# A change to a kernel

A Trainium2 kernel in Tile for eight cores. Each change is traced through the code before it is run; then its result is given, and at the end why.

## The inputs

From the reference program:

~~~python
kernel_name = 'mk_seq_postln_d1_jaxref_r8_859f54'
~~~

The reference program's inputs, by name, type and shape, before any split over the cores:

~~~text
L0_attn_x: bfloat16 [1, 2048, 128]
L0_attn_Wqkv: bfloat16 [1536, 128]
L0_attn_Wo: bfloat16 [128, 512]
L0_ffn_ln_g: bfloat16 [128]
L0_ffn_ln_b: bfloat16 [128]
L0_ffn_aw1: bfloat16 [128, 512]
L0_ffn_ab1: bfloat16 [512]
L0_ffn_aw2: bfloat16 [512, 128]
L0_ffn_ab2: bfloat16 [128]
L0_ffn_gate_w: bfloat16 [128, 6]
L0_ffn_gate_b: bfloat16 [6]
L0_ffn_ew1: bfloat16 [6, 128, 256]
L0_ffn_eb1: bfloat16 [6, 256]
L0_ffn_ew2: bfloat16 [6, 256, 128]
L0_ffn_eb2: bfloat16 [6, 128]
L0_ffn_gens: bfloat16 [4, 128, 128]
L0_ffn_gc_w: bfloat16 [256, 1]
L0_ffn_gc_b: bfloat16 [1]
~~~

## The kernel

This version passes the check below.

~~~python
import numpy as np
import ml_dtypes
from concourse import mybir
import concourse.bass as bass
from concourse.masks import make_identity
BF = mybir.dt.bfloat16
F32 = mybir.dt.float32
F32R = mybir.dt.float32r
I32 = mybir.dt.int32
U32 = mybir.dt.uint32
AF = mybir.ActivationFunctionType
OP = mybir.AluOpType
AX = mybir.AxisListType
ET = mybir.EngineType
T = 2048
D = 128
HD = 64
NEG = -1.0e30
EPS = 1e-5
SAFE = 70.0
LIM = 16.0 * SAFE
EPS2 = EPS * EPS / (1.0 + EPS)
KX = float(np.sqrt(128.0 / (1.0 + EPS)))
K1 = float(np.sqrt(128.0))
B_H = 0
B_AB = 2048
B_EX = 2200
B_EPS = 2976
B_G = 2980
B_W = 3008
CW = 648
def input_shard_spec():
    return {
        "L0_attn_Wqkv": (("core_a", "core_b", "hbm"), None),
        "L0_ffn_gens": (("core_a", "core_b"), None, None),
    }
def _tables():
    bf = ml_dtypes.bfloat16
    pos = np.arange(T, dtype=np.float32)[:, None]
    div = np.exp(np.arange(0, HD, 2, dtype=np.float32) * np.float32(-np.log(10000.0) / HD)).astype(np.float32)
    ang = (pos * div).astype(np.float32)
    pe = np.stack([np.sin(ang), np.cos(ang)], axis=-1).reshape(T, HD)
    pet = np.concatenate([pe.T, pe.T], axis=0)
    c = np.zeros((128, CW), np.float32)
    c[:, 0:128] = np.eye(128)
    s = np.arange(128)[:, None]
    t = np.arange(128)[None, :]
    c[:, 128:256] = np.where(t < s, 0.0, 1.0)
    c[:, 256:384] = np.eye(128) - 1.0 / 128.0
    c[:, 384:512] = np.where(t < s, NEG, 0.0)
    c[:64, 512:576] = 1.0
    c[64:, 576:640] = 1.0
    c[:, 640:648] = np.arange(8)[None, :]
    return np.concatenate([c, pet], axis=1).astype(bf)
def kernel(tc, ins, outs):
    nc = tc.nc
    P = 128
    x = ins["L0_attn_x"]
    out = outs[0]
    tab_d = nc.inline_tensor(_tables(), name="tab")
    pid = nc.sync.partition_id()
    groups = [list(range(8))]
    V = nc.vector
    stt = nc.vector.scalar_tensor_tensor
    mm = nc.tensor.matmul
    with (
        tc.sbuf_pool(name="sb", bufs=1) as sb,
        tc.sbuf_pool(name="wk", bufs=2) as wk,
        tc.sbuf_pool(name="pp", bufs=12) as ppool,
        tc.psum_pool(name="psS", bufs=2) as psS,
        tc.psum_pool(name="psO", bufs=2) as psO,
        tc.psum_pool(name="psM", bufs=2) as psM,
    ):
        with tc.manual_schedule(engines={ET.PE, ET.DVE, ET.Activation, ET.SP, ET.Pool}):
            wT = sb.tile([P, 320], BF, name="wT")
            xT = sb.tile([P, T], BF, name="xT")
            cst = sb.tile([P, CW + T], BF, name="cst")
            pet = cst[:, CW : CW + T]
            wq = sb.tile([96, 2, P], BF, name="wq")
            nc.sync.dma_start_transpose(out=xT[:, 0:512], in_=x[0, 0:512, :])
            nc.scalar.dma_start(out=wq[:], in_=ins["L0_attn_Wqkv"][:, :].rearrange("(n p) e -> p n e", p=96))
            nc.scalar.dma_start(out=pet[:, 0:512], in_=tab_d[:, CW : CW + 512])
            nc.sync.dma_start_transpose(out=xT[:, 512:1024], in_=x[0, 512:1024, :])
            nc.scalar.dma_start(out=pet[:, 512:1024], in_=tab_d[:, CW + 512 : CW + 1024])
            nc.sync.dma_start_transpose(out=xT[:, 1024:2048], in_=x[0, 1024:2048, :])
            nc.sync.dma_start(out=cst[:, 0:CW], in_=tab_d[:, 0:CW])
            nc.sync.dma_start(out=pet[:, 1024:2048], in_=tab_d[:, CW + 1024 : CW + 2048])
            nc.scalar.preload_act_table_set("exp_and_others")
            idt = sb.tile([P, P], BF, name="idt")
            make_identity(nc, idt[:])
            ident = idt[:]
            bz = sb.tile([P, B_W], BF, name="bz")
            nc.gpsimd.memset(bz[:], 0.0)
            nc.gpsimd.memset(bz[0:1, B_EPS : B_EPS + 1], float(np.sqrt(128.0 * EPS2)))
            nc.gpsimd.memset(bz[0:1, B_G : B_G + 8], NEG)
            spare = sb.tile([P, 12, 65], F32, name="spare")
            nc.gpsimd.memset(spare[:], 0.0)
            tri = cst[:, 128:256]
            cent = cst[:, 256:384]
            maskT = cst[:, 384:512]
            wz = sb.tile([P, 512], BF, name="wz")
            V.memset(wz[:], 0.0)
            selqk = sb.tile([P, P], BF, name="selqk")
            V.memset(selqk[:], 0.0)
            V.memset(selqk[0:64, 0:64], 1.0)
            V.memset(selqk[64:128, 64:128], 1.0)
            st_ = {}
            NSQ = 3
            def r32(name):
                return sb.tile([P, 256], F32R, name=name)
            gen = sb.tile([P, 256], BF, name="gen")
            nc.sync.dma_start(out=gen[:, 0:128], in_=ins["L0_ffn_gens"][0, :, :])
            nc.sync.dma_start_transpose(out=gen[:, 128:256], in_=ins["L0_ffn_gens"][0, :, :])
            B1 = r32("B1")
            nc.gpsimd.tensor_scalar(B1[:], gen[:], 1.0 / (1 << NSQ), None, OP.mult)
            idp = sb.tile([P, 256], F32, name="idp")
            nc.gpsimd.tensor_copy(idp[:, 0:128], ident)
            nc.gpsimd.tensor_copy(idp[:, 128:256], ident)
            BI = sb.tile([P, 256], F32, name="BI")
            nc.gpsimd.tensor_tensor(BI[:], B1[:], idp[:], OP.add)
            P1 = sb.tile([P, 256], F32, name="P1")
            nc.gpsimd.tensor_scalar(P1[:], B1[:], 0.25, None, OP.mult)
            nc.gpsimd.tensor_tensor(P1[:], P1[:], idp[:], OP.add)
            st_.update(B1=B1, BI=BI, P1=P1)
            a2T = sb.tile([P, 512], BF, name="a2T")
            nc.sync.dma_start_transpose(out=a2T[:], in_=ins["L0_ffn_aw2"][:, :])
            e2T = sb.tile([P, 1536], BF, name="e2T")
            e2v = ins["L0_ffn_ew2"][:, :, :].rearrange("e h d -> (e h) d")
            nc.sync.dma_start_transpose(out=e2T[:, 0:1024], in_=e2v[0:1024, :])
            nc.sync.dma_start_transpose(out=e2T[:, 1024:1536], in_=e2v[1024:1536, :])
            lsum = sb.tile([P, P], F32, name="lsum")
            V.memset(lsum[:], 0.0)
            V.memset(lsum[0:1, :], 1.0)
            V.memset(lsum[64:65, :], 1.0)
            ones = sb.tile([P, P], BF, name="ones")
            V.memset(ones[:], 1.0)
            va = sb.tile([P, 16, HD + 1], BF, name="va")
            V.memset(va[:, :, HD : HD + 1], 1.0)
            nhalf = sb.tile([P, 2], F32, name="nhalf")
            V.memset(nhalf[:], -0.5)
            u2 = [sb.tile([P, 129], F32, name=f"u2{h}") for h in range(2)]
            for h in range(2):
                nc.gpsimd.memset(u2[h][:, 128:129], float(np.sqrt(128.0 * EPS)))
            one1 = sb.tile([P, 1], F32, name="one1")
            V.memset(one1[:], 1.0)
            keep = sb.tile([P, 1], F32, name="keep")
            V.memset(keep[:], 1.0)
            pz = psM.tile([P, 512], F32, name="m")
            for _ in range(6):
                mm(pz[:], lhsT=wz[:, 0:128], rhs=wz[:], start=True, stop=True)
            pw = psS.tile([P, 2, 512], F32, name="s")[:, 0, :]
            for n in range(2):
                mm(pw[:, 96 * n : 96 * n + 96], lhsT=wq[:, n, :], rhs=ident[0:96, 0:96], start=True, stop=True)
            for _ in range(2):
                mm(pz[:], lhsT=wz[:, 0:128], rhs=wz[:], start=True, stop=True)
            V.tensor_copy(wT[:, 0:192], pw[:, 0:192])
            V.tensor_copy(wT[:, 192:256], wT[:, 64:128])
            V.tensor_copy(wT[:, 256:320], wT[:, 0:64])
            A = sb.tile([P, T], BF, name="A")
            B = sb.tile([P, T], BF, name="B")
            sq = sb.tile([P, T], BF, name="sq")
            nmx = sb.tile([P, 4], F32, name="nmx")
            run = sb.tile([P, 4], F32, name="run")
            sc = sb.tile([P, 3], F32, name="sc")
            flag = sb.tile([1, 1], I32, name="flag")
            pb_ = {}
            pa_ = {}
            def proj(c):
                cs = slice(512 * c, 512 * c + 512)
                a_ = psM.tile([P, 512], F32, name="m")[:]
                pa_[c] = a_
                mm(a_, lhsT=wT[:, 0:128], rhs=xT[:, cs], start=True, stop=False)
                mm(a_, lhsT=ident, rhs=pet[:, cs], start=False, stop=True)
            def projb(c):
                cs = slice(512 * c, 512 * c + 512)
                pb_[c] = psO.tile([P, 512], F32, name="o")
                mm(pb_[c][:], lhsT=wT[:, 192:320], rhs=xT[:, cs], start=True, stop=True)
            def aevac(c):
                cs = slice(512 * c, 512 * c + 512)
                if c < 2:
                    nc.scalar.activation(sq[:, cs], pa_[c], AF.Square)
                nc.scalar.activation(A[:, cs], pa_[c], AF.Identity)
            def badd(c):
                cs = slice(512 * c, 512 * c + 512)
                V.tensor_tensor(B[:, cs], pb_[c][:], pet[:, cs], OP.add)
            def swap(c):
                cs = slice(512 * c, 512 * c + 512)
                nc.sync.dma_start(out=B[0:64, cs], in_=A[64:128, cs])
                nc.sync.dma_start(out=B[64:128, cs], in_=A[0:64, cs])
            def square(c):
                cs = slice(512 * c, 512 * c + 512)
                V.tensor_tensor(sq[:, cs], A[:, cs], A[:, cs], OP.mult)
            pn_ = {}
            def bn(c):
                cs = slice(512 * c, 512 * c + 512)
                if c == 0:
                    pn = psS.tile([P, 2, 512], F32, name="s")[:, 0, :]
                else:
                    pn = psM.tile([P, 512], F32, name="m")[:]
                pn_[c] = pn
                mm(pn, lhsT=selqk[:], rhs=sq[:, cs], start=True, stop=True)
                V.tensor_reduce(nmx[:, c : c + 1], pn, AX.X, OP.max)
                if c > 0:
                    V.tensor_reduce(run[:, c : c + 1], nmx[:, 0 : c + 1], AX.X, OP.max)
            def bl(c):
                pn = pn_[c]
                src = nmx if c == 0 else run
                mm(pn[:, 0:1], lhsT=lsum[:], rhs=src[:, c : c + 1], start=True, stop=True)
                if c < 3:
                    V.tensor_scalar(sc[:, c : c + 1], pn[:, 0:1], LIM, 0.125, OP.is_le, OP.mult)
                else:
                    V.tensor_scalar(flag[:], pn[0:1, 0:1], LIM, None, OP.is_gt)
            pv_ = {}
            def v_mm(g):
                pv = psO.tile([P, 512], F32, name="o") if g == 0 else psM.tile([P, 512], F32, name="m")
                pv_[g] = pv
                for b in range(8):
                    bb = 8 * g + b
                    mm(pv[:, 64 * b : 64 * b + 64], lhsT=xT[:, 128 * bb : 128 * bb + 128], rhs=wT[:, 128:192], start=True, stop=True)
            def v_evac(g):
                src = pv_[g][:].rearrange("p (b d) -> p b d", d=64)
                dst = va[:, 8 * g : 8 * g + 8, 0:HD]
                V.tensor_copy(dst, src)
            an = [sb.tile([P, 8, HD], BF, name=f"an{h}") for h in range(2)]
            rcv = [sb.tile([P, 8, HD], BF, name=f"rcv{h}") for h in range(2)]
            def full(c):
                return [[(c, 2 * p, 0, 0), (c, 2 * p + 1, 0, 512)] for p in range(2 * c)]
            def diag(c):
                d = 4 * c
                return [(c, d, 0, 0), (c, d + 1, 1, 512), (c, d + 3, 3, 896)]
            po = {}
            stS = {}
            ptS = {}
            def qk(n_, piece):
                s_ = psS.tile([P, 2, 512], F32, name="s")
                sf = s_[:].rearrange("p a b -> p (a b)")
                for (c, sbk, off, pos) in piece:
                    n = 512 - 128 * off
                    h = pos // 512
                    k_ = (B if h == 0 else A)[64 * h : 64 * h + 64, 128 * sbk : 128 * sbk + 128]
                    q_ = (A if h == 0 else B)[64 * h : 64 * h + 64, 512 * c + 128 * off : 512 * c + 512]
                    mm(sf[:, pos : pos + n], lhsT=k_, rhs=q_, start=(pos % 512 == 0), stop=True, skip_group_check=True)
                for (c, sbk, off, pos) in piece:
                    if sbk >= 4 * c:
                        mm(sf[:, pos : pos + 128], lhsT=ident, rhs=maskT, start=False, stop=True, skip_group_check=True)
                stS[n_] = sf
            def ex(n_, piece, scale):
                tot = max(pos + 512 - 128 * off for (_, _, off, pos) in piece)
                pt = ppool.tile([P, 1024], BF, name="pt")
                nc.scalar.activation(pt[:, 0:tot], stS[n_][:, 0:tot], AF.Exp, scale=scale)
                ptS[n_] = pt
            def pv(n_, piece, chunk, last=False):
                first = chunk not in po
                if first:
                    po[chunk] = [psO.tile([P, 512], F32, name="o") for _ in range(2)]
                pt = ptS[n_]
                es = [e for e in piece if e[0] == chunk]
                for e in es:
                    (c, sbk, off, pos) = e
                    for tb in range(off, 4):
                        a = pos + 128 * (tb - off)
                        for h in range(2):
                            mm(
                                po[c][h][:, 65 * tb : 65 * tb + 65], lhsT=pt[64 * h : 64 * h + 64, a : a + 128],
                                rhs=va[64 * h : 64 * h + 64, sbk, :], start=first, stop=last and e is es[-1] and tb == 3, skip_group_check=True,
                            )
                        first = False
            def evac(c):
                p0, p1 = po[c]
                t1 = wk.tile([P, 260], F32, name="t1")
                if c < 1:
                    V.tensor_copy(t1[:], p1[:, 0:260])
                    V.tensor_tensor(t1[:], t1[:], p0[:, 0:260], OP.add)
                else:
                    stt(t1[:], p1[:, 0:260], keep[:], spare[:, 4 * c - 4 : 4 * c, :].rearrange("p a b -> p (a b)"), OP.mult, OP.add)
                    stt(t1[:], p0[:, 0:260], keep[:], t1[:], OP.mult, OP.add)
                yield
                tv = t1[:].rearrange("p (t d) -> p t d", d=65)
                rl = wk.tile([P, 4, 1], F32, name="rl")
                V.reciprocal(rl[:], tv[:, :, 64:65])
                V.tensor_tensor(an[c // 2][:, 4 * (c % 2) : 4 * (c % 2) + 4, :], tv[:, :, 0:64], rl[:].broadcast_to([P, 4, 64]), OP.mult)
            def exchange(h):
                with tc.collective(replica_groups=groups, shared_outs=[rcv[h][:]], sems=1) as cc:
                    (recv,) = cc.sems
                    cc.remote_dma_broadcast_einops(rcv[h][:], an[h][:], remote_sem=recv, rearrange="R p S f -> S p R f")
                    cc.wait_inc(recv, 16, acquire=[rcv[h][:]])
            lo, hi = slice(0, 128), slice(128, 256)
            def pair_mm(l0, r0, l1, r1):
                pe_ = psM.tile([P, 512], F32, name="m")
                mm(pe_[:, 0:128], lhsT=l0, rhs=r0, start=True, stop=True)
                mm(pe_[:, 128:256], lhsT=l1, rhs=r1, start=True, stop=True)
                return pe_[:, 0:256]
            def ex1():
                B1 = st_["B1"]
                B2 = r32("B2")
                V.tensor_copy(B2[:], pair_mm(B1[:, hi], B1[:, lo], B1[:, lo], B1[:, hi]))
                st_["B2"] = B2
            def ex2a():
                B1, B2, BI, P1 = st_["B1"], st_["B2"], st_["BI"], st_["P1"]
                B3 = r32("B3")
                V.tensor_copy(B3[:], pair_mm(B2[:, hi], B1[:, lo], B2[:, lo], B1[:, hi]))
                st_["B3"] = B3
            def ex2b():
                B2, B3, P1 = st_["B2"], st_["B3"], st_["P1"]
                Va = sb.tile([P, 256], F32, name="Va")
                stt(Va[:], B2[:], 1.0 / 20.0, P1[:], OP.mult, OP.add)
                Vt = r32("Vt")
                stt(Vt[:], B3[:], 1.0 / 120.0, Va[:], OP.mult, OP.add)
                st_["Vt"] = Vt
            def ex3():
                B2, BI = st_["B2"], st_["BI"]
                W = sb.tile([P, 256], F32, name="W")
                stt(W[:], B2[:], 0.5, BI[:], OP.mult, OP.add)
                st_["W"] = W
            def ex4():
                B3, Vt, W = st_["B3"], st_["Vt"], st_["W"]
                X = r32("X0")
                stt(X[:], pair_mm(B3[:, hi], Vt[:, lo], Vt[:, lo], B3[:, hi]), 1.0 / 6.0, W[:], OP.mult, OP.add)
                st_["X"] = X
            def exsq(i):
                X = st_["X"]
                X2 = r32(f"X{i}")
                V.tensor_copy(X2[:], pair_mm(X[:, hi], X[:, lo], X[:, lo], X[:, hi]))
                st_["X"] = X2
            it1 = [diag(0), [(0, 2, 2, 0)]] + full(1) + [diag(1), [(1, 6, 2, 0)]]
            it2 = full(2) + [diag(2), [(2, 10, 2, 0), (3, 14, 2, 256)]] + full(3) + [diag(3)]
            c1_ = [0, 0, 1, 1, 1, 1]
            def qk1(k):
                qk((1, k), it1[k])
            def ex1_(k):
                ex((1, k), it1[k], sc[:, c1_[k] : c1_[k] + 1])
            def pv1(k):
                pv((1, k), it1[k], c1_[k], last=k in (1, 5))
            def qk2(k):
                qk((2, k), it2[k])
            def ex2_(k):
                ex((2, k), it2[k], sc[:, 2:3] if k < 4 else 0.125)
            def pv2(k, c=None):
                c = (2 if k < 6 else 3) if c is None else c
                pv((2, k), it2[k], c, last=(k == 5 and c == 2) or k == 12)
            proj(0)
            aevac(0)
            projb(0)
            badd(0)
            proj(1)
            aevac(1)
            bn(0)
            projb(1)
            qk1(0)
            bl(0)
            badd(1)
            proj(2)
            ex1_(0)
            aevac(2)
            swap(2)
            bn(1)
            qk1(1)
            v_mm(0)
            ex1_(1)
            qk1(2)
            bl(1)
            ex1_(2)
            proj(3)
            aevac(3)
            swap(3)
            square(2)
            v_evac(0)
            qk1(3)
            ex1_(3)
            bn(2)
            pv1(0)
            square(3)
            qk1(4)
            ex1_(4)
            pv1(1)
            bl(2)
            qk1(5)
            list(evac(0))
            bn(3)
            ex1()
            ex1_(5)
            qk2(0)
            ex2_(0)
            qk2(1)
            ex2_(1)
            pv1(2)
            pv1(3)
            ex2a()
            qk2(2)
            ex2_(2)
            bl(3)
            ex2b()
            ex3()
            pv1(4)
            qk2(3)
            ex2_(3)
            pv1(5)
            wo = sb.tile([P, 512], BF, name="wo")
            nc.sync.dma_start(out=wo[:], in_=ins["L0_attn_Wo"][:, :])
            xTo = sb.tile([P, 2, P], BF, name="xTo")
            for h in range(2):
                nc.sync.dma_start(out=xTo[:, h, :], in_=xT[:, bass.ds(pid * 128 + h * 1024, 128)])
            rows = sb.tile([16, P], BF, name="rows")
            nc.sync.dma_start(out=rows[0:6, :], in_=ins["L0_ffn_eb2"][:, :])
            nc.sync.dma_start(out=rows[6:7, :], in_=ins["L0_ffn_ab2"][:].rearrange("(o f) -> o f", o=1))
            nc.sync.dma_start(out=rows[7:8, :], in_=ins["L0_ffn_ln_g"][:].rearrange("(o f) -> o f", o=1))
            nc.sync.dma_start(out=rows[8:9, :], in_=ins["L0_ffn_ln_b"][:].rearrange("(o f) -> o f", o=1))
            nc.sync.dma_start(out=rows[9:11, :], in_=ins["L0_ffn_gc_w"][:, :].rearrange("(o f) q -> o (f q)", o=2))
            aw1 = sb.tile([P, 512], BF, name="aw1")
            nc.sync.dma_start(out=aw1[:], in_=ins["L0_ffn_aw1"][:, :])
            ew1 = sb.tile([P, 6, 256], BF, name="ew1")
            nc.sync.dma_start(out=ew1[:], in_=ins["L0_ffn_ew1"][:, :, :].rearrange("e d h -> d e h"))
            gw = sb.tile([P, 8], BF, name="gw")
            V.memset(gw[:], 0.0)
            nc.sync.dma_start(out=gw[:, 0:6], in_=ins["L0_ffn_gate_w"][:, :])
            nc.sync.dma_start(out=bz[0:1, 0:512], in_=ins["L0_ffn_ab1"][:].rearrange("(o f) -> o f", o=1))
            nc.sync.dma_start(out=bz[0:1, 512:2048], in_=ins["L0_ffn_eb1"][:, :].rearrange("(o e) h -> o (e h)", o=1))
            nc.sync.dma_start(out=bz[0:1, B_G : B_G + 6], in_=ins["L0_ffn_gate_b"][:].rearrange("(o f) -> o f", o=1))
            gcb = sb.tile([1, 1], BF, name="gcb")
            nc.sync.dma_start(out=gcb[:], in_=ins["L0_ffn_gc_b"][:].rearrange("(o f) -> o f", o=1))
            rv = nc.values_load(flag[0:1, 0:1], engines=[ET.PE, ET.DVE, ET.Activation, ET.Pool, ET.SP])
            with tc.If(rv != 0):
                smt = sb.tile([P, T], F32, name="smt")
                nc.gpsimd.iota(smt[:], pattern=[[1, T]], base=0, channel_multiplier=-1, allow_small_or_imprecise_dtypes=True)
                res = sb.tile([P, 16, 65], F32, name="res")
                V.memset(res[:], 1.0)
                lim = sb.tile([P, 1], F32, name="lim")
                V.memset(lim[:], 0.0)
                qb = sb.tile([HD, P], BF, name="qb")
                sm = sb.tile([P, T], F32, name="sm")
                sx = sb.tile([P, T], BF, name="sx")
                pT = sb.tile([P, 16, P], BF, name="pT")
                sv = sb.tile([P, 8], F32, name="sv")
                with tc.For_i(0, 16, iteration_sync="reg_based") as b:
                    V.tensor_copy(qb[:], A[0:HD, bass.ds(b * 128, 128)])
                    V.tensor_scalar(sm[:], smt[:], lim[:], NEG, OP.is_gt, OP.mult)
                    for g in range(4):
                        sp_ = psM.tile([P, 512], F32, name="m")
                        mm(sp_[:], lhsT=qb[:], rhs=B[0:HD, 512 * g : 512 * g + 512], start=True, stop=True)
                        V.tensor_tensor(sm[:, 512 * g : 512 * g + 512], sm[:, 512 * g : 512 * g + 512], sp_[:], OP.add)
                    V.tensor_reduce(sv[:, 0:1], sm[:], AX.X, OP.max)
                    V.tensor_scalar(sv[:, 1:2], sv[:, 0:1], -0.125, None, OP.mult)
                    nc.scalar.activation(sx[:], sm[:], AF.Exp, bias=sv[:, 1:2], scale=0.125)
                    for g in range(4):
                        tp = psM.tile([P, 512], F32, name="m")
                        for j in range(4):
                            mm(tp[:, 128 * j : 128 * j + 128], lhsT=sx[:, 512 * g + 128 * j : 512 * g + 128 * j + 128], rhs=ident, start=True, stop=True)
                        V.tensor_copy(pT[:, 4 * g : 4 * g + 4, :].rearrange("p a b -> p (a b)"), tp[:])
                    ro = psM.tile([P, 512], F32, name="m")
                    for k in range(16):
                        mm(ro[:, 0:65], lhsT=pT[:, k, :], rhs=va[:, k, :], start=(k == 0), stop=(k == 15))
                    V.reciprocal(sv[:, 2:3], ro[:, 64:65])
                    V.tensor_scalar(res[:, bass.ds(b, 1), 0:64].rearrange("p o d -> p (o d)"), ro[:, 0:64], sv[:, 2:3], None, OP.mult)
                    V.tensor_scalar(lim[:], lim[:], 128.0, None, OP.add)
                V.tensor_copy(an[0][:, 0:4, :], res[:, 0:4, 0:64])
                V.tensor_copy(spare[:], res[:, 4:16, :])
                V.memset(keep[:], 0.0)
                nc.gpsimd.memset(A[0:64, 1536:2048], 0.0)
                nc.gpsimd.memset(B[64:128, 1536:2048], 0.0)
            list(evac(1))
            exchange(0)
            def prep_small():
                pc = psM.tile([P, 512], F32, name="m")
                mm(pc[:, 0:11], lhsT=rows[0:11, :], rhs=ident[0:11, 0:11], start=True, stop=True)
                colf = sb.tile([P, 16], F32, name="colf")
                V.tensor_copy(colf[:, 0:11], pc[:, 0:11])
                colb = sb.tile([P, 16], BF, name="colb")
                V.tensor_copy(colb[:, 0:11], pc[:, 0:11])
                gk = sb.tile([P, 1], F32, name="gk")
                V.tensor_scalar(gk[:], pc[:, 7:8], KX, None, OP.mult)
                ca = sb.tile([P, 130], BF, name="ca")
                nc.gpsimd.tensor_scalar(ca[:, 0:128], cent, -0.5, None, OP.mult)
                nc.gpsimd.tensor_scalar(ca[:, 128:129], colb[:, 9:10], 0.5, None, OP.mult)
                cb = sb.tile([P, 130], F32R, name="cb")
                nc.gpsimd.tensor_copy(cb[:, 0:128], cent)
                nc.gpsimd.tensor_copy(cb[:, 128:129], colf[:, 10:11])
                nc.gpsimd.tensor_copy(cb[:, 129:130], colf[:, 10:11])
                iota = sb.tile([P, 8], F32, name="iota")
                nc.gpsimd.tensor_copy(iota[:], cst[:, 640:648])
                st_.update(colf=colf, colb=colb, gk=gk, ca=ca, cb=cb, iota=iota)
            woT = sb.tile([P, 4, P], BF, name="woT")
            def prep_wo():
                ps = psM.tile([P, 512], F32, name="m")
                for j in range(4):
                    mm(ps[:, 128 * j : 128 * j + 128], lhsT=wo[:, 128 * j : 128 * j + 128], rhs=cent, start=True, stop=True)
                V.tensor_copy(woT[:].rearrange("p a b -> p (a b)"), ps[:])
            eall = sb.tile([P, 8, 256], BF, name="eall")
            def exlast():
                X = st_["X"]
                eb = sb.tile([P, 256], BF, name="eb")
                V.tensor_copy(eb[:], pair_mm(X[:, hi], X[:, lo], X[:, lo], X[:, hi]))
                with tc.collective(replica_groups=groups, shared_outs=[eall[:]], sems=1) as cc:
                    (recv,) = cc.sems
                    cc.remote_dma_broadcast_einops(eall[:], eb[:], remote_sem=recv, repeat="R p f -> S p R f")
                    cc.wait_inc(recv, 16, acquire=[eall[:]])
            RC = sb.tile([P, 129], BF, name="RC")
            def exR1():
                E = [eall[:, 2 * i, 0:128] for i in range(4)]
                ETr = [eall[:, 2 * i, 128:256] for i in range(4)]
                pr1 = psM.tile([P, 512], F32, name="m")
                mm(pr1[:, 0:128], lhsT=ETr[2], rhs=E[3], start=True, stop=True)
                mm(pr1[:, 128:256], lhsT=E[1], rhs=ETr[0], start=True, stop=True)
                r1 = r32("r1")
                V.tensor_copy(r1[:], pr1[:, 0:256])
                st_["r1"] = r1
            def exR2():
                r1 = st_["r1"]
                pr2 = psM.tile([P, 512], F32, name="m")
                mm(pr2[:, 0:128], lhsT=r1[:, 0:128], rhs=r1[:, 128:256], start=True, stop=True)
                RT = sb.tile([P, 128], F32R, name="RT")
                nc.scalar.activation(RT[:], pr2[:, 0:128], AF.Identity)
                st_["RT"] = RT
            def exR3():
                pr3 = psM.tile([P, 512], F32, name="m")
                mm(pr3[:, 0:130], lhsT=st_["RT"][:], rhs=st_["cb"][:], start=True, stop=True)
                nc.scalar.activation(RC[:], pr3[:, 0:129], AF.Identity, scale=0.25)
            w2 = sb.tile([P, 16, 129], BF, name="w2")
            def prep_a2(g):
                ps = psM.tile([P, 512], F32, name="m")
                for j in range(2):
                    k = 2 * g + j
                    mm(ps[:, 129 * j : 129 * j + 129], lhsT=a2T[:, 128 * k : 128 * k + 128], rhs=st_["ca"][:, 0:129], start=True, stop=True)
                if g == 1:
                    mm(ps[0:1, 260:389], lhsT=st_["colb"][:, 6:7], rhs=st_["ca"][:, 0:129], start=True, stop=True)
                V.tensor_copy(w2[:, 2 * g : 2 * g + 2, :].rearrange("p a b -> p (a b)"), ps[:, 0:258])
                if g == 1:
                    V.tensor_copy(bz[0:1, B_AB : B_AB + 128], ps[0:1, 260:388])
                    stt(bz[0:1, B_AB + 128 : B_AB + 129], gcb[:], 0.5, ps[0:1, 388:389], OP.mult, OP.add)
            def prep_e2(g):
                ps = (psM if g % 2 else psO).tile([P, 512], F32, name="m" if g % 2 else "o")
                for j in range(3):
                    k = 3 * g + j
                    mm(ps[:, 129 * j : 129 * j + 129], lhsT=e2T[:, 128 * k : 128 * k + 128], rhs=RC[:], start=True, stop=True)
                dst = w2[:, 4 + 3 * g : 7 + 3 * g, :].rearrange("p a b -> p (a b)")
                if g % 2 == 0:
                    nc.scalar.activation(dst, ps[:, 0:387], AF.Identity)
                else:
                    V.tensor_copy(dst, ps[:, 0:387])
            er = sb.tile([6, 129], BF, name="er")
            sel = sb.tile([6, 6, P], BF, name="sel")
            nc.gpsimd.tensor_copy(sel[:], idt[0:6, 0:6].rearrange("p (e o) -> p e o", o=1).broadcast_to([6, 6, P]))
            def prep_eb():
                ps = psM.tile([P, 512], F32, name="m")
                mm(ps[0:6, 0:129], lhsT=st_["colb"][:, 0:6], rhs=RC[:], start=True, stop=True)
                V.tensor_copy(er[:], ps[0:6, 0:129])
            pre_ = {}
            def pre(h):
                if h == 0:
                    pa = psM.tile([P, 512], F32, name="m")[:]
                    qa = [pa[:, 0:256], pa[:, 256:512]]
                else:
                    tt_ = psS.tile([P, 2, 512], F32, name="s")
                    py = tt_[:, 1, :]
                    qa = [tt_[:, 0, 0:256], psM.tile([P, 512], F32, name="m")[:, 0:256]]
                def resid():
                    mm(py[:, 128:129], lhsT=ones[:], rhs=bz[:, B_EPS : B_EPS + 1], start=True, stop=False, skip_group_check=True)
                    mm(py[:, 0:128], lhsT=xTo[:, h, :], rhs=cent, start=False, stop=False, skip_group_check=True)
                if h == 1:
                    resid()
                rv_ = rcv[h][:].rearrange("p r f -> p (r f)")
                for j in range(4):
                    mm(qa[j // 2][:, 128 * (j % 2) : 128 * (j % 2) + 128], lhsT=rv_[:, 128 * j : 128 * j + 128], rhs=ident,
                       start=True, stop=True, skip_group_check=True)
                aTt = [wk.tile([P, 2, P], BF, name=f"aT{j}") for j in range(2)]
                if h == 0:
                    V.tensor_copy(aTt[0][:].rearrange("p a b -> p (a b)"), qa[0])
                    V.tensor_copy(aTt[1][:].rearrange("p a b -> p (a b)"), qa[1])
                else:
                    V.tensor_copy(aTt[0][:].rearrange("p a b -> p (a b)"), qa[0])
                    nc.scalar.activation(aTt[1][:].rearrange("p a b -> p (a b)"), qa[1], AF.Identity)
                yield
                if h == 0:
                    py = psM.tile([P, 512], F32, name="m")[:]
                    resid()
                for j in range(4):
                    mm(py[:, 0:128], lhsT=aTt[j // 2][:, j % 2, :], rhs=woT[:, j, :], start=False, stop=(j == 3), skip_group_check=True)
                ss = wk.tile([P, 4], F32, name="ss")
                jk = wk.tile([P, 129], F32, name="jk")
                if h == 0:
                    yb = sb.tile([P, 129], F32, name="yb")
                    V.tensor_copy(yb[:], py[:, 0:129])
                    py = yb[:]
                    stt(jk[:], py, 1.0, py, OP.mult, OP.mult, accum_out=ss[:, 0:1])
                else:
                    nc.scalar.activation(jk[:], py[:, 0:129], AF.Square, accum_out=ss[:, 0:1])
                nc.gpsimd.tensor_tensor(ss[:, 1:2], ss[:, 0:1], nhalf[:, 0:1], OP.pow)
                nc.gpsimd.tensor_scalar(ss[:, 2:3], ss[:, 0:1], 128.0 * (EPS - EPS2), None, OP.add)
                nc.gpsimd.tensor_tensor(ss[:, 3:4], ss[:, 2:3], nhalf[:, 0:1], OP.pow)
                yield
                xh = wk.tile([P, P], BF, name="xh")
                nc.scalar.activation(xh[:], py[:, 0:128], AF.Identity, scale=ss[:, 1:2])
                yield
                px = psM.tile([P, 512], F32, name="m")[:, 0:128]
                mm(px, lhsT=xh[:], rhs=ident, start=True, stop=True, skip_group_check=True)
                xnT = wk.tile([P, P], BF, name="xnT")
                nc.scalar.activation(xnT[:], px, AF.Identity, scale=st_["gk"][:], bias=st_["colf"][:, 8:9])
                x1 = wk.tile([P, P], F32, name="x1")
                pre_[h] = (x1, xnT)
                yield
                V.tensor_scalar(x1[:], py[:, 0:128], ss[:, 3:4], 2.0 * K1, OP.mult, OP.mult)
            ob = [sb.tile([P, P], BF, name=f"ob{h}") for h in range(2)]
            oall = [sb.tile([P, 8, P], BF, name=f"oall{h}") for h in range(2)]
            pab_ = {}
            hid_ = {}
            ph_ = {}
            def ffn_fill(h, g, n=0):
                ph = psS.tile([P, 2, 512], F32, name="s")
                for _ in range(n):
                    mm(ph[:, 0, :], lhsT=wz[:, 0:128], rhs=wz[:], start=True, stop=True)
                for b in range(2):
                    for j in range(4):
                        k = 8 * g + 4 * b + j
                        mm(ph[:, b, 128 * j : 128 * j + 128], lhsT=bz[:, 128 * k : 128 * k + 128], rhs=ones[:], start=(j == 0), stop=False, skip_group_check=True)
                ph_[(h, g)] = ph
            def ffn_gate0(h):
                pab = psM.tile([P, 512], F32, name="m")
                pab_[h] = pab
                mm(pab[:, 0:129], lhsT=ones[:], rhs=bz[:, B_AB : B_AB + 129], start=True, stop=False, skip_group_check=True)
            pg_ = {}
            def ffn_gate1(h):
                pg = psM.tile([P, 512], F32, name="m")
                pg_[h] = pg
                mm(pg[:, 0:8], lhsT=ones[:], rhs=bz[:, B_G : B_G + 8], start=True, stop=False, skip_group_check=True)
                mm(pg[:, 0:8], lhsT=pre_[h][1][:], rhs=gw[:], start=False, stop=True, skip_group_check=True)
            def ffn_hid(h, g):
                xnT = pre_[h][1]
                if g == 0:
                    hid_[h] = wk.tile([P, 16, P], BF, name="hid")
                ph = ph_[(h, g)]
                for b in range(2):
                    for j in range(4):
                        k = 8 * g + 4 * b + j
                        if k < 4:
                            w_ = aw1[:, 128 * k : 128 * k + 128]
                        else:
                            w_ = ew1[:, (k - 4) // 2, 128 * ((k - 4) % 2) : 128 * ((k - 4) % 2) + 128]
                        mm(ph[:, b, 128 * j : 128 * j + 128], lhsT=w_, rhs=xnT[:], start=False, stop=(j == 3), skip_group_check=True)
                nc.scalar.activation(hid_[h][:, 8 * g : 8 * g + 8, :].rearrange("p a b -> p (a b)"), ph[:].rearrange("p a b -> p (a b)"), AF.Gelu)
            gt_ = {}
            def ffn_gate2(h):
                lg = pg_[h][:, 0:8]
                G = nc.gpsimd
                m8 = wk.tile([P, 8], F32, name="m8")
                V.max(m8[:], lg)
                ix = wk.tile([P, 8], U32, name="ix")
                V.max_index(ix[:], m8[:], lg)
                df = wk.tile([P, 1], F32, name="df")
                G.tensor_tensor(df[:], m8[:, 1:2], m8[:, 0:1], OP.subtract)
                ixf = wk.tile([P, 2], F32, name="ixf")
                G.tensor_copy(ixf[:], ix[:, 0:2])
                tA = wk.tile([P, 8], F32, name="tA")
                G.tensor_scalar(tA[:], st_["iota"][:], ixf[:, 0:1], None, OP.is_equal)
                tB = wk.tile([P, 8], F32, name="tB")
                G.tensor_scalar(tB[:], st_["iota"][:], ixf[:, 1:2], None, OP.is_equal)
                sA = wk.tile([P, 8], F32, name="sA")
                G.tensor_tensor(sA[:], tA[:], tB[:], OP.add)
                dA = wk.tile([P, 8], F32, name="dA")
                G.tensor_tensor(dA[:], tB[:], tA[:], OP.subtract)
                gt_[h] = (df, sA, dA)
            def ffn_gate3(h):
                df, sA, dA = gt_[h]
                th = wk.tile([P, 1], F32, name="th")
                nc.scalar.activation(th[:], df[:], AF.Tanh, scale=0.5)
                wv = wk.tile([P, 8], F32, name="wv")
                nc.gpsimd.tensor_scalar(wv[:], dA[:], th[:], None, OP.mult)
                nc.gpsimd.tensor_tensor(wv[:], wv[:], sA[:], OP.add)
                gt_[h] = wv
            acc_ = {}
            ua_ = {}
            def ffn_abelm(h):
                pab = pab_[h]
                for j in range(4):
                    mm(pab[:, 0:129], lhsT=hid_[h][:, j, :], rhs=w2[:, j, :], start=False, stop=(j == 3), skip_group_check=True)
            def ffn_abele(h):
                pab = pab_[h]
                acc = wk.tile([P, 129], F32, name="acc0")
                nc.scalar.activation(acc[:], pab[:, 0:129], AF.Identity)
                ua = wk.tile([P, P], F32, name="ua")
                nc.gpsimd.tensor_tensor(ua[:], pre_[h][0][:], acc[:, 0:128], OP.subtract)
                nc.gpsimd.tensor_tensor(ua[:], ua[:], acc[:, 0:128], OP.subtract)
                acc_[(h, 0)] = acc
                ua_[h] = ua
            pex_ = {}
            def ffn_ebias(h, g):
                pe_ = psM.tile([P, 512], F32, name="m") if g == 2 else psO.tile([P, 512], F32, name="o")
                pex_[(h, g)] = pe_
                for j in range(2):
                    mm(pe_[:, 129 * j : 129 * j + 129], lhsT=sel[:, 2 * g + j, :], rhs=er[:], start=(j == 0), stop=False, skip_group_check=True)
            def ffn_expm(h, g):
                ffn_ebias(h, g)
                pe_ = pex_[(h, g)]
                for j in range(2):
                    e = 2 * g + j
                    for k in range(2):
                        mm(pe_[:, 129 * j : 129 * j + 129], lhsT=hid_[h][:, 4 + 2 * e + k, :], rhs=w2[:, 4 + 2 * e + k, :], start=False, stop=(k == 1), skip_group_check=True)
            def ffn_expe(h, g):
                pe_ = pex_[(h, g)]
                for j in range(2):
                    e = 2 * g + j
                    a2 = wk.tile([P, 129], F32, name=f"acc{j}")
                    src = pe_[:, 129 * j : 129 * j + 129]
                    if e == 1:
                        nc.scalar.activation(a2[:], src, AF.Identity, scale=gt_[h][:, e : e + 1])
                    else:
                        stt(a2[:], src, gt_[h][:, e : e + 1], acc_[(h, j)][:], OP.mult, OP.add)
                    acc_[(h, j)] = a2
            def ffn_out(h):
                ua = ua_[h]
                a0, a1 = acc_[(h, 0)], acc_[(h, 1)]
                zt = wk.tile([P, 1], F32, name="zt")
                nc.scalar.activation(zt[:], a0[:, 128:129], AF.Tanh, bias=a1[:, 128:129])
                acc = wk.tile([P, 128], F32, name="accs")
                V.tensor_tensor(acc[:], a0[:, 0:128], a1[:, 0:128], OP.add)
                z1 = wk.tile([P, 1], F32, name="z1")
                nc.scalar.activation(z1[:], zt[:], AF.Identity, bias=one1[:])
                yield
                stt(u2[h][:, 0:128], acc[:, 0:128], z1[:], ua[:], OP.mult, OP.add)
                s2 = wk.tile([P, 2], F32, name="s2")
                jk = wk.tile([P, 129], F32, name="jk")
                if h == 0:
                    nc.scalar.activation(jk[:], u2[h][:], AF.Square, accum_out=s2[:, 0:1])
                else:
                    stt(jk[:], u2[h][:], 1.0, u2[h][:], OP.mult, OP.mult, accum_out=s2[:, 0:1])
                nc.gpsimd.tensor_tensor(s2[:, 1:2], s2[:, 0:1], nhalf[:, 0:1], OP.pow)
                yield
                V.tensor_scalar(ob[h][:], u2[h][:, 0:128], s2[:, 1:2], K1, OP.mult, OP.mult)
            def gather(h):
                with tc.collective(replica_groups=groups, shared_outs=[oall[h][:]], sems=1) as cc:
                    yield
                    (recv,) = cc.sems
                    cc.remote_dma_broadcast_einops(oall[h][:], ob[h][:], remote_sem=recv, repeat="R p f -> S p R f")
                    cc.wait_inc(recv, 16, acquire=[oall[h][:]])
                nc.sync.dma_start(out=out[0, 1024 * h : 1024 * h + 1024, :].rearrange("(r p) e -> p r e", p=P), in_=oall[h][:])
            pg0 = pre(0)
            nx = lambda g: next(g, None)
            q_ = lambda k: (qk2(k), ex2_(k))
            v_ = pv2
            q_(4)
            q_(5)
            ex4()
            v_(0)
            q_(6)
            v_mm(1)
            v_evac(1)
            exsq(1)
            q_(7)
            v_(1)
            q_(8)
            exsq(2)
            v_(2)
            v_(3)
            prep_small()
            q_(9)
            v_(4)
            exlast()
            v_(5, 2)
            ev2 = evac(2)
            next(ev2)
            q_(10)
            prep_wo()
            nx(pg0)
            q_(11)
            v_(5, 3)
            v_(6)
            q_(12)
            v_(7)
            nx(pg0)
            v_(8)
            v_(9)
            exR1()
            v_(10)
            list(ev2)
            v_(11)
            v_(12)
            list(evac(3))
            exchange(1)
            warm = wk.tile([P, 1], F32, name="warm")
            nc.scalar.activation(warm[:], keep[:], AF.Gelu)
            nx(pg0)
            exR2()
            nx(pg0)
            ffn_fill(0, 0)
            exR3()
            ffn_hid(0, 0)
            ffn_fill(0, 1)
            ffn_hid(0, 1)
            ffn_gate1(0)
            ffn_gate2(0)
            prep_a2(0)
            prep_e2(1)
            prep_e2(0)
            prep_a2(1)
            pg1 = pre(1)
            nx(pg1)
            prep_e2(2)
            ffn_gate3(0)
            prep_e2(3)
            nx(pg1)
            prep_eb()
            nx(pg0)
            ffn_fill(1, 0)
            ffn_gate0(0)
            ffn_abelm(0)
            ffn_expm(0, 0)
            nx(pg1)
            nx(pg1)
            nx(pg1)
            ffn_abele(0)
            ffn_fill(1, 1)
            ffn_expe(0, 0)
            ffn_gate1(1)
            ffn_gate2(1)
            ffn_hid(1, 0)
            ffn_gate3(1)
            ffn_hid(1, 1)
            ffn_expm(0, 1)
            ffn_expe(0, 1)
            ffn_expm(0, 2)
            ffn_expe(0, 2)
            o0 = ffn_out(0)
            nx(o0)
            ffn_gate0(1)
            ffn_abelm(1)
            ffn_abele(1)
            ffn_expm(1, 0)
            ffn_expe(1, 0)
            ga0 = gather(0)
            next(ga0)
            nx(o0)
            ffn_expm(1, 1)
            ffn_expe(1, 1)
            nx(o0)
            list(ga0)
            ga1 = gather(1)
            next(ga1)
            ffn_expm(1, 2)
            ffn_expe(1, 2)
            o1 = ffn_out(1)
            nx(o1)
            nx(o1)
            nx(o1)
            list(ga1)
~~~

## The check

Each version is built for the chip and then run in the instruction-level simulator with its race detector on. The run must end, and the outputs must be finite and agree with the reference within bounds. A version can fail by a data race, a semaphore race, a deadlock, NaN or inf, wrong values, a read of memory that it has not written, or a refusal by the build. The simulator fills memory that was never written with NaN and refuses most reads of bytes that still belong to an earlier tile. Tile gives a tile its slot at its first write; tiles of one tag take their slots in the order in which the code first writes them, while other ready work may be reordered; a deadlock over slots is found when the kernel is built. The race detector takes semaphore waits and drains, with what follows from them, as order. Queue order serves between TensorE's matmuls and transposes, except in the row-tile case below; on another engine it does not order a compute instruction's write after an earlier compute instruction's read, whatever the distance. It also counts as data races, when nothing orders them, two engines on one PSUM bank and 32-partition quadrant, reads included; two matmuls from different row tiles of one tiling mode into one bank and quadrant; and two Pool instructions in which different Q7 cores both read or both write the same 16 partitions, the cores being counted from each operand's start partition. A wait on an engine's compute instruction covers its earlier compute instructions. Most reads of SBUF or PSUM bytes last written under another tensor's name are refused, padding included.

## Change 1, to the kernel above

~~~diff
--- before.py
+++ after.py
@@ -693,16 +693,16 @@
                     e = 2 * g + j
                     for k in range(2):
                         mm(pe_[:, 129 * j : 129 * j + 129], lhsT=hid_[h][:, 4 + 2 * e + k, :], rhs=w2[:, 4 + 2 * e + k, :], start=False, stop=(k == 1), skip_group_check=True)
+            def ffn_expe1(h):
+                a2 = wk.tile([P, 129], F32, name="acc1")
+                nc.scalar.activation(a2[:], pex_[(h, 0)][:, 129:258], AF.Identity, scale=gt_[h][:, 1:2])
+                acc_[(h, 1)] = a2
             def ffn_expe(h, g):
                 pe_ = pex_[(h, g)]
-                for j in range(2):
+                for j in range(2 if g else 1):
                     e = 2 * g + j
                     a2 = wk.tile([P, 129], F32, name=f"acc{j}")
-                    src = pe_[:, 129 * j : 129 * j + 129]
-                    if e == 1:
-                        nc.scalar.activation(a2[:], src, AF.Identity, scale=gt_[h][:, e : e + 1])
-                    else:
-                        stt(a2[:], src, gt_[h][:, e : e + 1], acc_[(h, j)][:], OP.mult, OP.add)
+                    stt(a2[:], pe_[:, 129 * j : 129 * j + 129], gt_[h][:, e : e + 1], acc_[(h, j)][:], OP.mult, OP.add)
                     acc_[(h, j)] = a2
             def ffn_out(h):
                 ua = ua_[h]
@@ -778,15 +778,15 @@
             nc.scalar.activation(warm[:], keep[:], AF.Gelu)
             nx(pg0)
             exR2()
+            ffn_fill(0, 0)
             nx(pg0)
-            ffn_fill(0, 0)
+            ffn_fill(0, 1)
             exR3()
             ffn_hid(0, 0)
-            ffn_fill(0, 1)
-            ffn_hid(0, 1)
+            prep_a2(0)
             ffn_gate1(0)
             ffn_gate2(0)
-            prep_a2(0)
+            ffn_hid(0, 1)
             prep_e2(1)
             prep_e2(0)
             prep_a2(1)
@@ -803,26 +803,28 @@
             ffn_abelm(0)
             ffn_expm(0, 0)
             nx(pg1)
+            ffn_expe1(0)
             nx(pg1)
             nx(pg1)
             ffn_abele(0)
+            ffn_expm(0, 1)
+            ffn_gate1(1)
+            ffn_hid(1, 0)
             ffn_fill(1, 1)
             ffn_expe(0, 0)
-            ffn_gate1(1)
             ffn_gate2(1)
-            ffn_hid(1, 0)
             ffn_gate3(1)
             ffn_hid(1, 1)
-            ffn_expm(0, 1)
             ffn_expe(0, 1)
             ffn_expm(0, 2)
-            ffn_expe(0, 2)
-            o0 = ffn_out(0)
-            nx(o0)
             ffn_gate0(1)
             ffn_abelm(1)
             ffn_abele(1)
             ffn_expm(1, 0)
+            ffn_expe1(1)
+            ffn_expe(0, 2)
+            o0 = ffn_out(0)
+            nx(o0)
             ffn_expe(1, 0)
             ga0 = gather(0)
             next(ga0)
~~~

### Trace

1. Hunks in order.
   - Hunk 1: a new `ffn_expe1(h)` takes the `e == 1` case out of `ffn_expe`. It is an ACT scale of `pex_[(h, 0)][:, 129:258]` into a `wk` tile named `acc1`. `ffn_expe(h, 0)` now runs only j = 0.
   - Hunk 2: `ffn_fill(0, 0)` and `ffn_fill(0, 1)` move earlier (tag `s`, psS). `prep_a2(0)` moves before `ffn_gate1(0)` (tag `m`, psM). `ffn_hid(0, 1)` moves after `ffn_gate2(0)`.
   - Hunk 3: `ffn_expe1(0)` is placed before the px step of `pre(1)`. `ffn_expm(0, 1)` (tag `o`), `ffn_gate1(1)` and `ffn_hid(1, 0)` move before `ffn_fill(1, 1)`. `ffn_gate0(1)` through `ffn_expm(1, 0)` and `ffn_expe1(1)` move ahead of `ffn_expe(0, 2)` and the first step of `ffn_out(0)`. Tags touched: `s`, `m`, `o`, `acc0`, `acc1`, `ua`, `hid`.

2. Operands of `ffn_expe1`. ACT reads PSUM columns 129..257 in fp32, inside one 2 KiB bank (512 fp32), with a [128, 1] scale `gt_[h][:, 1:2]`, and writes SBUF. This is the instruction that the `e == 1` branch held. For h = 0, `gt_[0] = wv` is set in `ffn_gate3(0)`, before the call; for h = 1, `ffn_gate3(1)` also precedes it. The bank is written by `ffn_expm(h, 0)`, called earlier both times. The operands are legal and already written.

3. Does any psS slot form a cycle after the fills move? Two slots of two banks each.
   - `ffn_fill(0, 0)` and `ffn_fill(0, 1)` take both, after the `q_(11)` and `q_(12)` tiles, whose Exp reads precede them in code.
   - Next is `tt_` in the first `nx(pg1)`, on the slot of fill (0,0), freed by the Gelu of `ffn_hid(0, 0)`.
   - Then `ffn_fill(1, 0)`, on the slot of fill (0,1), freed by the Gelu of `ffn_hid(0, 1)`, also earlier.
   - Then `ffn_fill(1, 1)`, on `tt_`, whose last reader is the `x1` line in the fifth step of `pg1`. That is the third of the three nearby `nx(pg1)` calls and precedes it.
   No cycle.

4. psM, two slots, in new write order: pr2, px0, pr3, a2(0), pg0, e2(1), a2(1), qa1, e2(3), eb, pab0, px1, pg1, expm(0,2), pab1.
   - pr3 waits for pr2's ACT evacuation `RT`; a2(0) for the `xnT` read of px0; pg0 for `RC`; e2(1) for the a2(0) copy; a2(1) for `V.max_index`.
   - pab0 follows the e2(3) copy; px1 follows the `er` copy; pg1 follows ACT's `xnT` of h = 1; expm(0,2) follows `ffn_abele(0)`, ahead in code; pab1 follows `ffn_gate2(1)`.
   Each freeing instruction stands earlier in code and depends only on earlier ones. Closed.

5. psO, two slots: e2(0), e2(2), expm(0,0), expm(0,1), expm(1,0). expm(0,0) follows the ACT evacuation of e2(0), and expm(0,1) that of e2(2). expm(1,0) needs the bank of expm(0,0), read by `ffn_expe1(0)` and by the single stt of `ffn_expe(0, 0)`, both ahead. ACT and DVE do read one bank there, and the Trainium skill's PSUM page says any two engines on the same bank × quadrant collide; these are accesses to one tile, and Tile serializes any same-bank pair of engines within a tensor. Closed.

6. SBUF tags in `wk`, two slots each. A shared name is a shared tag here, as all `m` tiles in the two-slot psM show. The question is whether `acc0` still has at most two tiles alive. First writes in the new code order:
   - #1 `ffn_abele(0)`, ACT. Readers: two Pool `ua` lines and the stt of `ffn_expe(0, 0)`.
   - #2 `ffn_expe(0, 0)`, DVE, reads #1.
   - #3 `ffn_expe(0, 1)`, j = 0, reads #2 and takes #1's slot. #1's readers are all earlier, so this is fine.
   - #4 `ffn_abele(1)`, ACT, takes #2's slot. #2's last reader is `ffn_expe(0, 1)`, earlier; fine.
   - #5 `ffn_expe(0, 2)`, j = 0: `stt(a2[:], ..., acc_[(h, j)][:], OP.mult, OP.add)`, where `acc_[(0, 0)]` is #3.

7. Where does #5 go? The slots hold #3 and #4. #3 is released only once its last reader has run, and that reader is the very stt that writes #5. So #5 cannot take #3's slot: the instruction would wait for its own completion. #4 is `acc_[(1, 0)]`, whose readers are the Pool `ua` lines of h = 1 and the stt of `ffn_expe(1, 0)`. That stt comes after `ffn_expe(0, 2)` in DVE order, and its own output is #6 of `acc0`, which is first written after #5. Neither slot can free before #5 needs one.

8. Could reordering rescue it? `tc.manual_schedule(engines={ET.PE, ET.DVE, ...})` lists DVE, and the tiles of one tag are first written in code order, so `ffn_expe(1, 0)` does not overtake. In the old order `ffn_expe(0, 2)` ran before `ffn_abele(1)`: #4 was then written by `ffn_expe(0, 2)` into #2's slot while #3 was read, with two alive, and `ffn_abele(1)` came next, onto #3's slot. Moving `ffn_abele(1)` ahead is what makes three alive.

9. `acc1` checked the same way. #1 `ffn_expe1(0)`; #2 `ffn_expe(0, 1)`, j = 1, reads #1; #3 `ffn_expe1(1)`, on #1's slot, free. #4 is `ffn_expe(0, 2)`, j = 1, which reads #2, while #3 waits for `ffn_expe(1, 1)`, later still. The same cycle appears a second time, independently of step 7.

10. Remaining tags. `ua`: one tile per h, two slots. `hid`: two tiles, two slots. `gt_` and its `wv`: one per h. `xh`, `xnT` and `x1`: one per h. None of these adds a third live tile. `prep_a2(0)` needs `ca`, written by Pool in `prep_small`, which is called long before.

11. Weighing. The bank traffic and the new ACT line hold. The two-slot tags `acc0` and `acc1` each need a third live tile at `ffn_expe(0, 2)`, certain on every schedule since code order fixes it. A cycle over slots is found when the kernel is built, so the forecast is a deadlock reported at that point, ahead of any numeric or race result.

Verdict before the run: it deadlocks (chance of passing: 4 in 100).

### Result

The version deadlocked.

~~~text
concourse.bass_interp.DeadlockException: Deadlock detected!
Tile acc0_1193 (needed by I-1194, InstTensorScalarPtr from kernel.py::705) is waiting for a slot of tag 'acc0' (without tag= or offset=, a tile's tag is its name) of pool 'wk' (bufs=2); all of that tag's slots are held by acc0_1162, acc0_1179.
If the tiles on a line above must be live at the same time, raise bufs= for their tag or give some of them another tag.
Core 0, ins I-1196, InstTensorScalarPtr from kernel.py::705 deadlocked waiting for instruction I-1194, InstTensorScalarPtr from kernel.py::705 to start in instruction I-1196
Core 0, ins I-1198, InstActivation from kernel.py::711 deadlocked waiting for instruction I-1194, InstTensorScalarPtr from kernel.py::705 to complete in instruction I-1198
Core 0, ins I-1198, InstActivation from kernel.py::711 deadlocked waiting for instruction I-1196, InstTensorScalarPtr from kernel.py::705 to complete in instruction I-1198
Core 0, ins I-1200, InstTensorTensor from kernel.py::713 deadlocked waiting for instruction I-1194, InstTensorScalarPtr from kernel.py::705 to complete in instruction I-1200
Core 0, ins I-1200, InstTensorTensor from kernel.py::713 deadlocked waiting for instruction I-1196, InstTensorScalarPtr from kernel.py::705 to complete in instruction I-1200
Core 0, ins I-1202, InstActivation from kernel.py::715 deadlocked waiting for instruction I-1198, InstActivation from kernel.py::711 to complete in instruction I-1202
Core 0, ins I-1204, InstTensorScalarPtr from kernel.py::705 deadlocked waiting for instruction I-1200, InstTensorTensor from kernel.py::713 to start in instruction I-1204
Core 0, ins I-1204, InstTensorScalarPtr from kernel.py::705 deadlocked waiting for instruction I-1194, InstTensorScalarPtr from kernel.py::705 to start in instruction I-1204
Core 0, ins I-1207, InstTensorScalarPtr from kernel.py::717 deadlocked waiting for instruction I-1200, InstTensorTensor from kernel.py::713 to complete in instruction I-1207
[cut]
~~~

## Trying a fix

Steps 6 and 7 found it: acc0_1193, needed by I-1194 at line 705, is #5; holders acc0_1162 and acc0_1179 are #3 and #4. Step 9 adds acc1. The moved h = 1 calls mix the halves, so each half needs its own tags.

~~~diff
--- before.py
+++ after.py
@@ -674,5 +674,5 @@
             def ffn_abele(h):
                 pab = pab_[h]
-                acc = wk.tile([P, 129], F32, name="acc0")
+                acc = wk.tile([P, 129], F32, name=f"acc0h{h}")
                 nc.scalar.activation(acc[:], pab[:, 0:129], AF.Identity)
                 ua = wk.tile([P, P], F32, name="ua")
@@ -695,5 +695,5 @@
                         mm(pe_[:, 129 * j : 129 * j + 129], lhsT=hid_[h][:, 4 + 2 * e + k, :], rhs=w2[:, 4 + 2 * e + k, :], start=False, stop=(k == 1), skip_group_check=True)
             def ffn_expe1(h):
-                a2 = wk.tile([P, 129], F32, name="acc1")
+                a2 = wk.tile([P, 129], F32, name=f"acc1h{h}")
                 nc.scalar.activation(a2[:], pex_[(h, 0)][:, 129:258], AF.Identity, scale=gt_[h][:, 1:2])
                 acc_[(h, 1)] = a2
@@ -702,5 +702,5 @@
                 for j in range(2 if g else 1):
                     e = 2 * g + j
-                    a2 = wk.tile([P, 129], F32, name=f"acc{j}")
+                    a2 = wk.tile([P, 129], F32, name=f"acc{j}h{h}")
                     stt(a2[:], pe_[:, 129 * j : 129 * j + 129], gt_[h][:, e : e + 1], acc_[(h, j)][:], OP.mult, OP.add)
                     acc_[(h, j)] = a2
~~~

Each half's chain then has one tile read and one written, so two slots per tag suffice, for both accumulators. Two more tags of two 516-byte slots add about 2 KiB per partition to roughly 155 KiB, under the usable 208 KiB. Counting the live PSUM tiles in code order gives at most two in psS, psM and psO. The remaining risk is a race or value fault that the build failure hid. Chance of passing: 90 in 100.

The patched version passed the check.

The pass confirms that separate tags per half remove the deadlock and that the build fits; the patched version was not run on a chip. The message names no calls; that `acc0_1162` and `acc0_1179` are #3 and #4 follows from the count of first writes in code order. The patch cures the fault and keeps all of the change's order, at the price of SBUF space. Raising `bufs=` is another place to mend, untried. The `acc1` edits were not tested alone.

## Why change 1 failed

The rule that decides is Tile's: tiles of one tag share its slots, take them at first write in code order, and hold them until their last access, here a read, has finished, so a writing instruction cannot reuse the slot of a tile it reads. The check states the slot at first write and the code order; the message shows the writing instruction waiting for a slot while two tiles hold both. Before the change, `ffn_expe(0, 2)` preceded `ffn_abele(1)`, which kept at most two `acc0` tiles alive.

On a chip. The build stops while the instructions are being ordered, so no program exists and nothing reaches a chip.

The trace in hindsight. Steps 6 and 7 decided it, and both hold. The result bears out step 8: code order did not let `ffn_expe(1, 0)` overtake, as I-1204, likely its stt, is listed as waiting for I-1194. The second cycle in step 9, on `acc1`, was not run by itself; in the lines printed, I-1196, likely the stt of j = 1, is listed only as waiting for I-1194.

To carry over. When a change reorders writes or reads of tiles that share a tag, list that tag's first writes in the new order. At each, count the new tile and the earlier ones still to be read or written, the reads of the writing instruction included, and compare the count with `bufs`.
